# A change to a kernel

A Trainium2 kernel in Tile. Each change is traced through the code before it is run; then its result is given, and at the end why.

## The inputs

From the reference program:

~~~python
kernel_name = 'mk_recurrent_d1_jaxref_r2_9a3359'
_drawn_inputs = setup_inputs
def setup_inputs(seed: int=0):
    np.random.seed(seed)
    _w = jnp.asarray
    def _L0_attn_setup():
        import jax, jax.numpy as jnp
        import numpy as np
        D_MODEL = 512
        N_HEADS = 16
        D_K = D_MODEL // N_HEADS
        WINDOW = 256
        NEG_INF = -1e+30
        key = jax.random.key(seed)
        ks = jax.random.split(key, 9)
        d = D_MODEL
        scale = 0.02
        return {'x': jax.random.normal(ks[0], (1, 1024, d), dtype=jnp.float32), 'Wq': jax.random.normal(ks[1], (d, d), dtype=jnp.float32) * scale, 'bq': jax.random.normal(ks[2], (d,), dtype=jnp.float32) * scale, 'Wk': jax.random.normal(ks[3], (d, d), dtype=jnp.float32) * scale, 'bk': jax.random.normal(ks[4], (d,), dtype=jnp.float32) * scale, 'Wv': jax.random.normal(ks[5], (d, d), dtype=jnp.float32) * scale, 'bv': jax.random.normal(ks[6], (d,), dtype=jnp.float32) * scale, 'Wo': jax.random.normal(ks[7], (d, d), dtype=jnp.float32) * scale, 'bo': jax.random.normal(ks[8], (d,), dtype=jnp.float32) * scale}
    _L0_attn_in = _L0_attn_setup()
    def _L0_ffn_setup():
        import jax, jax.numpy as jnp
        import numpy as np
        MAX_VAL = 100.0
        key = jax.random.key(seed)
        k1, k2, k3 = jax.random.split(key, 3)
        B, S, D_IN, D_OUT = (4, 4096, 512, 512)
        x = jax.random.normal(k1, (B, S, D_IN), dtype=jnp.float32)
        weights = jax.random.normal(k2, (D_OUT, D_IN), dtype=jnp.float32)
        scale = jnp.ones((D_OUT,), dtype=jnp.float32)
        bias = jax.random.normal(k3, (D_OUT,), dtype=jnp.float32)
        return {'x': x, 'weights': weights, 'scale': scale, 'bias': bias}
    _L0_ffn_in = _L0_ffn_setup()
    _d = {'L0_attn_x': _L0_attn_in['x'], 'L0_attn_Wq': _L0_attn_in['Wq'], 'L0_attn_bq': _L0_attn_in['bq'], 'L0_attn_Wk': _L0_attn_in['Wk'], 'L0_attn_bk': _L0_attn_in['bk'], 'L0_attn_Wv': _L0_attn_in['Wv'], 'L0_attn_bv': _L0_attn_in['bv'], 'L0_attn_Wo': _L0_attn_in['Wo'], 'L0_attn_bo': _L0_attn_in['bo'], 'L0_ffn_weights': _L0_ffn_in['weights'], 'L0_ffn_scale': _L0_ffn_in['scale'], 'L0_ffn_bias': _L0_ffn_in['bias']}
    _x0 = _d['L0_attn_x']
    _d['L0_attn_x'] = jax.random.normal(jax.random.fold_in(jax.random.key(seed), 1), (8, 1024, 512), dtype=_x0.dtype)
    del _x0
    return _d
def setup_inputs(seed=0):
    import zlib
    import numpy as np
    out = dict(_drawn_inputs(seed))
    spreads = {'L0_ffn_scale': (1.0, 0.2)}
    factors = {'L0_attn_bq': 22.212, 'L0_attn_bk': 64.0, 'L0_ffn_bias': 3.253}
    for name, (base, spread) in spreads.items():
        noise = np.random.default_rng([zlib.crc32(name.encode()), seed]).standard_normal(out[name].shape)
        drawn = base * np.exp(spread * noise) if base else spread * noise
        out[name] = jnp.asarray(drawn.astype(out[name].dtype))
    for name, factor in factors.items():
        out[name] = (out[name] * factor).astype(out[name].dtype)
    return out
~~~

## The kernel

This version passes the check below.

~~~python
import math
from contextlib import ExitStack
import concourse.bass as bass
import concourse.tile as tile
from concourse import mybir
from concourse.masks import make_causal_mask, make_identity
from concourse._compat import with_exitstack
F32 = mybir.dt.float32
AF = mybir.ActivationFunctionType
ALU = mybir.AluOpType
P = 128
B = 8
L = 1024
D = 512
H = 16
DK = D // H
WINDOW = 256
NT = L // P
NC = D // P
NK = NT // 2
EPS = 1e-5
MAX_VAL = 100.0
MASKED = 1e30
assert WINDOW == 2 * P
@with_exitstack
def tile_gated_window_attention(
    ctx: ExitStack,
    tc: tile.TileContext,
    x: bass.AP,
    wq: bass.AP,
    bq: bass.AP,
    wk: bass.AP,
    bk: bass.AP,
    wv: bass.AP,
    bv: bass.AP,
    wo: bass.AP,
    bo: bass.AP,
    fw: bass.AP,
    fscale: bass.AP,
    fbias: bass.AP,
    out: bass.AP,
):
    nc = tc.nc
    PSUM = bass.MemoryType.PSUM
    const = ctx.enter_context(tc.tile_pool(name="const", bufs=1))
    xpool = ctx.enter_context(tc.tile_pool(name="xpool", bufs=12))
    seq = ctx.enter_context(tc.tile_pool(name="seq", bufs=1))
    heads = ctx.enter_context(tc.tile_pool(name="heads", bufs=2))
    probs = ctx.enter_context(tc.tile_pool(name="probs", bufs=8))
    probsT = ctx.enter_context(tc.tile_pool(name="probsT", bufs=3))
    tmp = ctx.enter_context(tc.tile_pool(name="tmp", bufs=6))
    small = ctx.enter_context(tc.tile_pool(name="small", bufs=6))
    ps_s = ctx.enter_context(tc.tile_pool(name="ps_s", bufs=2, space=PSUM))
    ps_t = ctx.enter_context(tc.tile_pool(name="ps_t", bufs=3, space=PSUM))
    ps_a = ctx.enter_context(tc.tile_pool(name="ps_a", bufs=1, space=PSUM))
    def bank(name):
        return ps_t.tile([P, 512], F32, tag="bank", name=name)
    def temp(name):
        return tmp.tile([P, 512], F32, tag="tmp", name=name)
    copies = [0]
    def evacuate(dst, src):
        copies[0] += 1
        if copies[0] % 2:
            nc.vector.tensor_copy(dst, src)
        else:
            nc.scalar.copy(dst, src)
    xt = {}
    def load_x(b, it):
        t = xpool.tile([P, D], F32, tag="x", name=f"x_{b}_{it}")
        nc.sync.dma_start(t, x[b, it * P : (it + 1) * P, :])
        xt[b, it] = t
    for it in range(4):
        load_x(0, it)
    ident = const.tile([P, P], F32, name="ident")
    make_identity(nc, ident)
    neg_half = const.tile([P, 4], F32, name="neg_half")
    nc.gpsimd.memset(neg_half, -0.5)
    mask = const.tile([P, 2, NK, P], F32, name="mask")
    nc.gpsimd.memset(mask[:, 0], 0.0)
    make_causal_mask(nc, mask[:, 1, 0, :], MASKED)
    for k in range(1, NK):
        nc.gpsimd.tensor_copy(mask[:, 1, k, :], mask[:, 1, 0, :])
    bq_c = const.tile([P, NC], F32, name="bq_c")
    bk_c = const.tile([P, NC], F32, name="bk_c")
    with nc.allow_non_contiguous_dma(reason="two 2 KiB bias vectors, once"):
        nc.scalar.dma_start(bq_c, bq.rearrange("(c p) -> p c", p=P))
        nc.scalar.dma_start(bk_c, bk.rearrange("(c p) -> p c", p=P))
    rows = {}
    for name, src in (("bv", bv), ("bo", bo), ("fscale", fscale), ("fbias", fbias)):
        t = const.tile([P, D], F32, name=f"{name}_r")
        nc.scalar.dma_start(t, src.partition_broadcast(P))
        rows[name] = t
    wT = {}
    def load_weight(name, src):
        stage = []
        for half in range(2):
            t = probs.tile([P, 2, D], F32, tag="p", name=f"{name}_{half}")
            nc.scalar.dma_start(
                t, src[half * 2 * P : (half + 1) * 2 * P, :].rearrange("(o p) d -> p o d", p=P)
            )
            stage.append(t)
        dst = const.tile([P, NC, D], F32, name=f"{name}T")
        for c in range(NC):
            ps = bank(f"{name}T_{c}")
            for o in range(NC):
                nc.tensor.transpose(
                    ps[:, o * P : (o + 1) * P],
                    stage[o // 2][:, o % 2, c * P : (c + 1) * P],
                    ident,
                )
            if name == "fw":
                nc.vector.tensor_scalar(dst[:, c, :], ps, 0.0, 2.0, ALU.is_ge, ALU.mult)
                nc.vector.tensor_scalar(dst[:, c, :], dst[:, c, :], -1.0, None, ALU.add)
            else:
                evacuate(dst[:, c, :], ps)
        wT[name] = dst
    for name, src in (("wv", wv), ("fw", fw), ("wq", wq), ("wk", wk), ("wo", wo)):
        load_weight(name, src)
    xnT = {}
    def layer_norm(b, its):
        if b not in xnT:
            xnT[b] = seq.tile([P, NC, L], F32, tag="xnT", name=f"xnT_{b}")
        n = len(its)
        mv = small.tile([P, 4, 2], F32, tag="mv", name=f"mv_{b}_{its[0]}")
        for i, it in enumerate(its):
            st = small.tile([P, 6], F32, tag="st", name=f"st_{b}_{it}")
            nc.vector.bn_stats(st, xt[b, it])
            nc.vector.bn_aggr(mv[:, i, :], st)
        rstd = small.tile([P, 4], F32, tag="rstd", name=f"rstd_{b}_{its[0]}")
        nc.vector.tensor_scalar(rstd[:, :n], mv[:, :n, 1], EPS, None, ALU.add)
        nc.gpsimd.tensor_tensor(rstd[:, :n], rstd[:, :n], neg_half[:, :n], ALU.pow)
        for i, it in enumerate(its):
            xn = temp(f"xn_{b}_{it}")
            nc.vector.tensor_scalar(
                xn, xt[b, it], mv[:, i, 0:1], rstd[:, i : i + 1], ALU.subtract, ALU.mult
            )
            ps = bank(f"xnT_ps_{b}_{it}")
            for c in range(NC):
                nc.tensor.transpose(
                    ps[:, c * P : (c + 1) * P], xn[:, c * P : (c + 1) * P], ident
                )
            evacuate(
                xnT[b][:, :, it * P : (it + 1) * P],
                ps.rearrange("p (c t) -> p c t", c=NC),
            )
    vt, gt, qt, kt = {}, {}, {}, {}
    def project_tokens(ps, b, it, w):
        for c in range(NC):
            nc.tensor.matmul(
                ps,
                lhsT=xnT[b][:, c, it * P : (it + 1) * P],
                rhs=w[:, c, :],
                start=(c == 0),
                stop=(c == NC - 1),
            )
    def values(b):
        v = seq.tile([P, NT, D], F32, tag="v", name=f"v_{b}")
        for it in range(NT):
            ps = bank(f"v_ps_{b}_{it}")
            project_tokens(ps, b, it, wT["wv"])
            nc.vector.tensor_tensor(v[:, it, :], ps, rows["bv"], ALU.add)
        vt[b] = v
    def gates(b):
        g = seq.tile([P, NT, D], F32, tag="g", name=f"g_{b}")
        for it in range(NT):
            ps = bank(f"y_ps_{b}_{it}")
            project_tokens(ps, b, it, wT["fw"])
            y = temp(f"y_{b}_{it}")
            nc.vector.tensor_tensor(y, ps, rows["fscale"], ALU.mult)
            nc.gpsimd.tensor_tensor(y, y, rows["fbias"], ALU.add)
            nc.vector.tensor_scalar(y, y, MAX_VAL, -MAX_VAL, ALU.min, ALU.max)
            e = temp(f"e_{b}_{it}")
            nc.vector.scalar_tensor_tensor(e, y, -1.0, y, ALU.mult, ALU.min)
            nc.scalar.activation(e, e, AF.Exp)
            nc.vector.scalar_tensor_tensor(g[:, it, :], y, 0.0, e, ALU.is_ge, ALU.max)
            nc.vector.tensor_scalar(e, e, 1.0, None, ALU.add)
            nc.vector.reciprocal(e, e)
            nc.gpsimd.tensor_tensor(e, y, e, ALU.mult)
            nc.gpsimd.tensor_tensor(g[:, it, :], g[:, it, :], e, ALU.mult)
        gt[b] = g
    def queries_keys(b, g):
        q = heads.tile([P, L], F32, tag="qa", name=f"q_{b}_{g}", bufs=5)
        k = heads.tile([P, L], F32, tag="k", name=f"k_{b}_{g}")
        for dst, w, bias in ((q, wT["wq"], bq_c), (k, wT["wk"], bk_c)):
            for half in range(2):
                cols = slice(half * 512, (half + 1) * 512)
                ps = bank(f"qk_ps_{b}_{g}_{half}")
                for c in range(NC):
                    nc.tensor.matmul(
                        ps,
                        lhsT=w[:, c, g * P : (g + 1) * P],
                        rhs=xnT[b][:, c, cols],
                        start=(c == 0),
                        stop=(c == NC - 1),
                    )
                if dst is q:
                    nc.vector.tensor_scalar(
                        q[:, cols], ps, bias[:, g : g + 1], -1.0 / math.sqrt(DK),
                        ALU.add, ALU.mult,
                    )
                else:
                    nc.scalar.activation(
                        k[:, cols], ps, AF.Identity, bias=bias[:, g : g + 1], scale=1.0
                    )
        qt[b, g] = q
        kt[b, g] = k.rearrange("p (t two j) -> p two t j", two=2, j=P)
    aT = {}
    class Group:
        def __init__(self, b, g, c):
            self.b, self.g, self.c = b, g, c
            self.njt = NK * (1 + c)
            self.sums = small.tile([P, NK, 4], F32, tag="sums", name=f"sums_{b}_{g}_{c}")
            self.av = None
    def scores(grp, pt, h, k):
        b, g, c, njt = grp.b, grp.g, grp.c, grp.njt
        it = 2 * k + c
        hs = slice(h * DK, (h + 1) * DK)
        ps = ps_s.tile([P, 2, 512], F32, tag="s", name=f"s_{b}_{g}_{c}_{h}_{k}")
        for par in range(1 + c):
            nc.tensor.matmul(
                ps[:, par, :],
                lhsT=qt[b, g][hs, it * P : (it + 1) * P],
                rhs=kt[b, g][hs, par, :, :],
                start=True,
                stop=True,
            )
        low = small.tile([P, 1], F32, tag="low", name=f"low_{b}_{g}_{c}_{h}_{k}")
        n = njt * P
        nc.vector.tensor_tensor_reduce(
            out=pt[:, :n],
            in0=ps.rearrange("p a j -> p (a j)")[:, :n],
            in1=mask.rearrange("p a t j -> p (a t j)")[:, 2 * NK * P - n :],
            scale=1.0,
            scalar=3.0e38,
            op0=ALU.add,
            op1=ALU.min,
            accum_out=low,
        )
        nc.scalar.activation(
            pt[:, :n], pt[:, :n], AF.Exp, bias=low, scale=-1.0,
            accum_out=grp.sums[:, k, h : h + 1],
        )
    def transpose_probs(unit, slot):
        grp, hp, kp, pts = unit
        ps = bank(f"pT_ps_{grp.b}_{grp.g}_{grp.c}_{hp}_{kp}_{slot}")
        for hh in range(2):
            for kk in range(2):
                o = (hh * 2 + kk) * P
                nc.tensor.transpose(
                    ps[:, o : o + P], pts[hh, kk][:, slot * P : (slot + 1) * P], ident
                )
        pT = probsT.tile([P, 512], F32, tag="pT", name=f"pT_{grp.b}_{grp.g}_{grp.c}_{hp}_{kp}_{slot}")
        evacuate(pT, ps)
        return pT
    def attend(unit, slot, pT):
        grp, hp, kp, _ = unit
        b, g, c = grp.b, grp.g, grp.c
        if grp.av is None:
            grp.av = ps_a.tile([P, 512], F32, tag="av", name=f"av_{b}_{g}_{c}")
        jt = 2 * (slot % NK) + slot // NK
        for hh in range(2):
            h = 2 * hp + hh
            nc.tensor.matmul(
                grp.av[h * DK : (h + 1) * DK, kp * 256 : (kp + 1) * 256],
                lhsT=vt[b][:, jt, g * P + h * DK : g * P + (h + 1) * DK],
                rhs=pT[:, hh * 256 : (hh + 1) * 256],
                start=(slot == 0),
                stop=(slot == grp.njt - 1),
            )
    def normalise(grp):
        b, g, c = grp.b, grp.g, grp.c
        if (b, g) not in aT:
            aT[b, g] = heads.tile([P, L], F32, tag="qa", name=f"aT_{b}_{g}", bufs=5)
        r = temp(f"r_{b}_{g}_{c}")
        nc.vector.reciprocal(
            r.rearrange("p (n d) -> p n d", d=DK),
            grp.sums.rearrange("p k h -> p (k h)").unsqueeze(2).to_broadcast([P, NK * 4, DK]),
        )
        ps = bank(f"rT_ps_{b}_{g}_{c}")
        for k in range(NK):
            nc.tensor.transpose(ps[:, k * P : (k + 1) * P], r[:, k * P : (k + 1) * P], ident)
        rT = temp(f"rT_{b}_{g}_{c}")
        nc.scalar.copy(rT, ps)
        nc.vector.tensor_tensor(aT[b, g][:, c * 512 : (c + 1) * 512], grp.av, rT, ALU.mult)
    pending = []
    ready = []
    def drain_ready():
        while ready:
            unit, slot, pT, last = ready.pop(0)
            attend(unit, slot, pT)
            if last:
                normalise(unit[0])
    def drain_pending(count):
        for _ in range(min(count, len(pending))):
            unit, slot, last = pending.pop(0)
            ready.append((unit, slot, transpose_probs(unit, slot), last))
    def attention(b, g, c):
        grp = Group(b, g, c)
        for hp in range(2):
            for kp in range(2):
                pts = {}
                per_step = -(-len(pending) // 4)
                for kk in range(2):
                    for hh in range(2):
                        pt = probs.tile(
                            [P, L], F32, tag="p", name=f"p_{b}_{g}_{c}_{hp}_{kp}_{hh}_{kk}"
                        )
                        pts[hh, kk] = pt
                        scores(grp, pt, 2 * hp + hh, 2 * kp + kk)
                        drain_ready()
                        drain_pending(per_step)
                unit = (grp, hp, kp, pts)
                end = hp == 1 and kp == 1
                for slot in range(grp.njt):
                    pending.append((unit, slot, end and slot == grp.njt - 1))
    def flush():
        while pending or ready:
            drain_pending(2)
            drain_ready()
    def output(b, it):
        ps = bank(f"o_ps_{b}_{it}")
        col = (it % 2) * 512 + (it // 2) * P
        for g in range(NC):
            nc.tensor.matmul(
                ps,
                lhsT=aT[b, g][:, col : col + P],
                rhs=wT["wo"][:, g, :],
                start=(g == 0),
                stop=(g == NC - 1),
            )
        s = temp(f"s_{b}_{it}")
        nc.vector.tensor_tensor(s, ps, rows["bo"], ALU.add)
        nc.gpsimd.tensor_tensor(s, s, gt[b][:, it, :], ALU.mult)
        nc.gpsimd.tensor_tensor(s, s, xt[b, it], ALU.add)
        nc.sync.dma_start(out[b, it * P : (it + 1) * P, :], s)
    for it in range(4, NT):
        load_x(0, it)
    layer_norm(0, [0, 1, 2, 3])
    layer_norm(0, [4, 5, 6, 7])
    for b in range(B):
        more = b + 1 < B
        if more:
            for it in range(4):
                load_x(b + 1, it)
        values(b)
        gates(b)
        queries_keys(b, 0)
        for g in range(NC):
            attention(b, g, 0)
            if g + 1 < NC:
                queries_keys(b, g + 1)
            elif more:
                layer_norm(b + 1, [0, 1, 2, 3])
            attention(b, g, 1)
        flush()
        for it in range(NT):
            output(b, it)
            if more and it < 4:
                load_x(b + 1, 4 + it)
        if more:
            layer_norm(b + 1, [4, 5, 6, 7])
_INS = [
    "L0_attn_x",
    "L0_attn_Wq",
    "L0_attn_bq",
    "L0_attn_Wk",
    "L0_attn_bk",
    "L0_attn_Wv",
    "L0_attn_bv",
    "L0_attn_Wo",
    "L0_attn_bo",
    "L0_ffn_weights",
    "L0_ffn_scale",
    "L0_ffn_bias",
]
_OUTS = [((B, L, D), "float32")]
def kernel(**inputs):
    import numpy as _np
    import concourse.bacc as _bacc
    import concourse.tile as _tile
    from concourse import mybir as _mybir
    from concourse.bass_utils import run_bass_kernel_spmd as _run
    nc = _bacc.Bacc("TRN2", target_bir_lowering=False, num_devices=1)
    arrays, args = {}, []
    for name in _INS:
        a = _np.ascontiguousarray(inputs[name])
        arrays[f"in_{name}_dram"] = a
        args.append(
            nc.dram_tensor(
                f"in_{name}_dram", a.shape, _mybir.dt.from_np(a.dtype), kind="ExternalInput"
            ).ap()
        )
    for i, (shape, dtype) in enumerate(_OUTS):
        dt = _mybir.dt.from_np(_np.dtype(dtype))
        args.append(nc.dram_tensor(f"out_{i}_dram", shape, dt, kind="ExternalOutput").ap())
    with _tile.TileContext(nc) as tc:
        tile_gated_window_attention(tc, *args)
    r = _run(nc, [arrays], core_ids=[0])
    got = tuple(r.results[0][f"out_{i}_dram"] for i in range(len(_OUTS)))
    return got[0]
~~~

## The check

Each version is built for the chip and then run in the instruction-level simulator with its race detector on. The run must end, and the outputs must be finite and agree with the reference within bounds. A version can fail by a data race, a semaphore race, a deadlock, NaN or inf, wrong values, a read of memory that it has not written, or a refusal by the build. The simulator fills memory that was never written with NaN and refuses most reads of bytes that still belong to an earlier tile. Tile gives a tile its slot at its first write; tiles of one tag take their slots in the order in which the code first writes them, while other ready work may be reordered; a deadlock over slots is found when the kernel is built.

## Change 1, to the kernel above

~~~diff
--- before.py
+++ after.py
@@ -3,11 +3,13 @@
 import concourse.bass as bass
 import concourse.tile as tile
 from concourse import mybir
-from concourse.masks import make_causal_mask, make_identity
+from concourse.masks import make_identity
 from concourse._compat import with_exitstack
 F32 = mybir.dt.float32
+BF16 = mybir.dt.bfloat16
 AF = mybir.ActivationFunctionType
 ALU = mybir.AluOpType
+AX = mybir.AxisListType
 P = 128
 B = 8
 L = 1024
@@ -17,11 +19,29 @@
 WINDOW = 256
 NT = L // P
 NC = D // P
-NK = NT // 2
+NH = P // DK
+HALF = 512
 EPS = 1e-5
 MAX_VAL = 100.0
-MASKED = 1e30
-assert WINDOW == 2 * P
+MASKED = -1e30
+LOWEST = -3.0e38
+SCALE = 1.0 / math.sqrt(DK)
+NW = L // WINDOW
+MT = P // NW
+assert MT == 32 and DK == 32 and NW == 4
+S_QUADS = [
+    [(4, 0, 512)],
+    [(5, 0, 512)],
+    [(6, 0, 512)],
+    [(7, 0, 512)],
+    [(7, 512, 1024)],
+    [(4, 512, 640), (6, 512, 896)],
+    [(5, 512, 768), (1, 0, 256)],
+    [(3, 0, 512)],
+    [(0, 0, 128), (2, 0, 384)],
+]
+T_QUADS = [(1, [0]), (1, [1]), (1, [2]), (1, [3]), (1, [4]), (1, [5, 7]), (1, [6]),
+           (0, [0]), (0, [1, 3]), (0, [2])]
 @with_exitstack
 def tile_gated_window_attention(
     ctx: ExitStack,
@@ -42,21 +62,75 @@
 ):
     nc = tc.nc
     PSUM = bass.MemoryType.PSUM
-    const = ctx.enter_context(tc.tile_pool(name="const", bufs=1))
-    xpool = ctx.enter_context(tc.tile_pool(name="xpool", bufs=12))
-    seq = ctx.enter_context(tc.tile_pool(name="seq", bufs=1))
-    heads = ctx.enter_context(tc.tile_pool(name="heads", bufs=2))
-    probs = ctx.enter_context(tc.tile_pool(name="probs", bufs=8))
-    probsT = ctx.enter_context(tc.tile_pool(name="probsT", bufs=3))
-    tmp = ctx.enter_context(tc.tile_pool(name="tmp", bufs=6))
-    small = ctx.enter_context(tc.tile_pool(name="small", bufs=6))
-    ps_s = ctx.enter_context(tc.tile_pool(name="ps_s", bufs=2, space=PSUM))
-    ps_t = ctx.enter_context(tc.tile_pool(name="ps_t", bufs=3, space=PSUM))
-    ps_a = ctx.enter_context(tc.tile_pool(name="ps_a", bufs=1, space=PSUM))
-    def bank(name):
-        return ps_t.tile([P, 512], F32, tag="bank", name=name)
+    def pool(name, bufs, **kw):
+        return ctx.enter_context(tc.tile_pool(name=name, bufs=bufs, **kw))
+    const = pool("const", 1)
+    xpool = pool("xpool", 4)
+    xres = pool("xres", 3)
+    seq = pool("seq", 3)
+    vpool = pool("vpool", 12)
+    qk = pool("qk", 2)
+    heads = pool("heads", 5)
+    probs = pool("probs", 3)
+    tmp = pool("tmp", 5)
+    parts = pool("parts", 2)
+    rows_p = pool("rows", 2)
+    small = pool("small", 4)
+    spill = pool("spill", 2, space=bass.MemoryType.DRAM)
+    ps_q = pool("ps_q", 1, space=PSUM)
+    ps_a = pool("ps_a", 1, space=PSUM)
+    ps_t = pool("ps_t", 2, space=PSUM)
+    def bank(name, dtype=F32, n=512):
+        return ps_t.tile([P, n], dtype, tag="bank", name=name)
     def temp(name):
-        return tmp.tile([P, 512], F32, tag="tmp", name=name)
+        return tmp.tile([P, D], F32, tag="tmp", name=name)
+    def tokens(a, b, it):
+        return a[b].rearrange("(w m) d -> m w d", w=NW)[it * MT : (it + 1) * MT]
+    xt = {}
+    def load_x(b, it):
+        t = xpool.tile([P, D], F32, tag="x", name=f"x_{b}_{it}")
+        nc.sync.dma_start(t, tokens(x, b, it))
+        xt[b, it] = t
+    for it in range(4):
+        load_x(0, it)
+    ident = const.tile([P, P], F32, name="ident")
+    make_identity(nc, ident)
+    identb = const.tile([P, P], BF16, name="identb")
+    nc.vector.tensor_copy(identb, ident)
+    neg_half = const.tile([P, 4], F32, name="neg_half")
+    nc.gpsimd.memset(neg_half, -0.5)
+    ones = const.tile([P, DK], F32, name="ones")
+    nc.gpsimd.memset(ones, 1.0)
+    neg1 = const.tile([P, P], BF16, name="neg1")
+    nc.gpsimd.memset(neg1, -1.0)
+    after = const.tile([P, P], BF16, name="after")
+    place_of = const.tile([P, P], BF16, name="place_of")
+    stage = const.tile([P, P], F32, name="stage")
+    nc.gpsimd.memset(after, 0.0)
+    nc.gpsimd.memset(stage, 0.0)
+    for h in range(NH):
+        nc.vector.tensor_copy(
+            stage[h * MT : (h + 1) * MT, :].rearrange("r (m w) -> r m w", w=NW),
+            ident[h * MT : (h + 1) * MT, h * MT : (h + 1) * MT].unsqueeze(2).to_broadcast([MT, MT, NW]),
+        )
+        rows = after[h * MT : (h + 1) * MT, :].rearrange("r (m w) -> r m w", w=NW)
+        nc.gpsimd.affine_select(
+            out=rows, in_=rows, compare_op=ALU.is_ge, fill=MASKED, base=0,
+            pattern=[[-1, MT], [0, NW]], channel_multiplier=1,
+        )
+    nc.vector.tensor_copy(place_of, stage)
+    bq_c = const.tile([P, NC], F32, name="bq_c")
+    bk_c = const.tile([P, NC], F32, name="bk_c")
+    bv_c = const.tile([P, NC], F32, name="bv_c")
+    with nc.allow_non_contiguous_dma(reason="three 2 KiB bias vectors, once"):
+        for t, src in ((bq_c, bq), (bk_c, bk), (bv_c, bv)):
+            nc.scalar.dma_start(t, src.rearrange("(c p) -> p c", p=P))
+    rows = {}
+    for name, src in (("bo", bo), ("fscale", fscale), ("fbias", fbias)):
+        t = const.tile([P, D], F32, name=f"{name}_r")
+        nc.scalar.dma_start(t, src.partition_broadcast(P))
+        rows[name] = t
+    wT = {}
     copies = [0]
     def evacuate(dst, src):
         copies[0] += 1
@@ -64,62 +138,31 @@
             nc.vector.tensor_copy(dst, src)
         else:
             nc.scalar.copy(dst, src)
-    xt = {}
-    def load_x(b, it):
-        t = xpool.tile([P, D], F32, tag="x", name=f"x_{b}_{it}")
-        nc.sync.dma_start(t, x[b, it * P : (it + 1) * P, :])
-        xt[b, it] = t
-    for it in range(4):
-        load_x(0, it)
-    ident = const.tile([P, P], F32, name="ident")
-    make_identity(nc, ident)
-    neg_half = const.tile([P, 4], F32, name="neg_half")
-    nc.gpsimd.memset(neg_half, -0.5)
-    mask = const.tile([P, 2, NK, P], F32, name="mask")
-    nc.gpsimd.memset(mask[:, 0], 0.0)
-    make_causal_mask(nc, mask[:, 1, 0, :], MASKED)
-    for k in range(1, NK):
-        nc.gpsimd.tensor_copy(mask[:, 1, k, :], mask[:, 1, 0, :])
-    bq_c = const.tile([P, NC], F32, name="bq_c")
-    bk_c = const.tile([P, NC], F32, name="bk_c")
-    with nc.allow_non_contiguous_dma(reason="two 2 KiB bias vectors, once"):
-        nc.scalar.dma_start(bq_c, bq.rearrange("(c p) -> p c", p=P))
-        nc.scalar.dma_start(bk_c, bk.rearrange("(c p) -> p c", p=P))
-    rows = {}
-    for name, src in (("bv", bv), ("bo", bo), ("fscale", fscale), ("fbias", fbias)):
-        t = const.tile([P, D], F32, name=f"{name}_r")
-        nc.scalar.dma_start(t, src.partition_broadcast(P))
-        rows[name] = t
-    wT = {}
     def load_weight(name, src):
-        stage = []
+        st = probs.tile([P, NC, D], F32, tag="p", name=f"{name}_st")
         for half in range(2):
-            t = probs.tile([P, 2, D], F32, tag="p", name=f"{name}_{half}")
             nc.scalar.dma_start(
-                t, src[half * 2 * P : (half + 1) * 2 * P, :].rearrange("(o p) d -> p o d", p=P)
-            )
-            stage.append(t)
-        dst = const.tile([P, NC, D], F32, name=f"{name}T")
+                st[:, half * 2 : half * 2 + 2, :],
+                src[half * 2 * P : (half + 1) * 2 * P, :].rearrange("(o p) d -> p o d", p=P),
+            )
+        dst = const.tile([P, NC, D], BF16 if name == "fw" else F32, name=f"{name}T")
         for c in range(NC):
             ps = bank(f"{name}T_{c}")
             for o in range(NC):
                 nc.tensor.transpose(
-                    ps[:, o * P : (o + 1) * P],
-                    stage[o // 2][:, o % 2, c * P : (c + 1) * P],
-                    ident,
+                    ps[:, o * P : (o + 1) * P], st[:, o, c * P : (c + 1) * P], ident
                 )
             if name == "fw":
-                nc.vector.tensor_scalar(dst[:, c, :], ps, 0.0, 2.0, ALU.is_ge, ALU.mult)
-                nc.vector.tensor_scalar(dst[:, c, :], dst[:, c, :], -1.0, None, ALU.add)
+                sg = temp(f"sign_{c}")
+                nc.vector.tensor_scalar(sg, ps, 0.0, 2.0, ALU.is_ge, ALU.mult)
+                nc.vector.tensor_scalar(dst[:, c, :], sg, -1.0, None, ALU.add)
+            elif name == "wo":
+                nc.vector.tensor_scalar(dst[:, c, :], ps, 0.5, None, ALU.mult)
             else:
                 evacuate(dst[:, c, :], ps)
         wT[name] = dst
-    for name, src in (("wv", wv), ("fw", fw), ("wq", wq), ("wk", wk), ("wo", wo)):
-        load_weight(name, src)
     xnT = {}
     def layer_norm(b, its):
-        if b not in xnT:
-            xnT[b] = seq.tile([P, NC, L], F32, tag="xnT", name=f"xnT_{b}")
         n = len(its)
         mv = small.tile([P, 4, 2], F32, tag="mv", name=f"mv_{b}_{its[0]}")
         for i, it in enumerate(its):
@@ -130,235 +173,350 @@
         nc.vector.tensor_scalar(rstd[:, :n], mv[:, :n, 1], EPS, None, ALU.add)
         nc.gpsimd.tensor_tensor(rstd[:, :n], rstd[:, :n], neg_half[:, :n], ALU.pow)
         for i, it in enumerate(its):
+            half = it // 4
+            if (b, half) not in xnT:
+                xnT[b, half] = seq.tile([P, NC, HALF], F32, tag="xnT", name=f"xnT_{b}_{half}")
             xn = temp(f"xn_{b}_{it}")
             nc.vector.tensor_scalar(
-                xn, xt[b, it], mv[:, i, 0:1], rstd[:, i : i + 1], ALU.subtract, ALU.mult
+                xn, xt.pop((b, it)), mv[:, i, 0:1], rstd[:, i : i + 1], ALU.subtract, ALU.mult
             )
             ps = bank(f"xnT_ps_{b}_{it}")
             for c in range(NC):
                 nc.tensor.transpose(
                     ps[:, c * P : (c + 1) * P], xn[:, c * P : (c + 1) * P], ident
                 )
-            evacuate(
-                xnT[b][:, :, it * P : (it + 1) * P],
+            nc.scalar.copy(
+                xnT[b, half][:, :, (it % 4) * P : (it % 4 + 1) * P],
                 ps.rearrange("p (c t) -> p c t", c=NC),
             )
-    vt, gt, qt, kt = {}, {}, {}, {}
-    def project_tokens(ps, b, it, w):
+    def xn_cols(b, it):
+        return xnT[b, it // 4][:, :, (it % 4) * P : (it % 4 + 1) * P]
+    vt, qt, kt, gd = {}, {}, {}, {}
+    def values(b, it):
+        ps = bank(f"v_ps_{b}_{it}")
+        xc = xn_cols(b, it)
         for c in range(NC):
             nc.tensor.matmul(
-                ps,
-                lhsT=xnT[b][:, c, it * P : (it + 1) * P],
-                rhs=w[:, c, :],
-                start=(c == 0),
-                stop=(c == NC - 1),
-            )
-    def values(b):
-        v = seq.tile([P, NT, D], F32, tag="v", name=f"v_{b}")
-        for it in range(NT):
-            ps = bank(f"v_ps_{b}_{it}")
-            project_tokens(ps, b, it, wT["wv"])
-            nc.vector.tensor_tensor(v[:, it, :], ps, rows["bv"], ALU.add)
-        vt[b] = v
-    def gates(b):
-        g = seq.tile([P, NT, D], F32, tag="g", name=f"g_{b}")
-        for it in range(NT):
-            ps = bank(f"y_ps_{b}_{it}")
-            project_tokens(ps, b, it, wT["fw"])
-            y = temp(f"y_{b}_{it}")
-            nc.vector.tensor_tensor(y, ps, rows["fscale"], ALU.mult)
-            nc.gpsimd.tensor_tensor(y, y, rows["fbias"], ALU.add)
-            nc.vector.tensor_scalar(y, y, MAX_VAL, -MAX_VAL, ALU.min, ALU.max)
-            e = temp(f"e_{b}_{it}")
-            nc.vector.scalar_tensor_tensor(e, y, -1.0, y, ALU.mult, ALU.min)
-            nc.scalar.activation(e, e, AF.Exp)
-            nc.vector.scalar_tensor_tensor(g[:, it, :], y, 0.0, e, ALU.is_ge, ALU.max)
-            nc.vector.tensor_scalar(e, e, 1.0, None, ALU.add)
-            nc.vector.reciprocal(e, e)
-            nc.gpsimd.tensor_tensor(e, y, e, ALU.mult)
-            nc.gpsimd.tensor_tensor(g[:, it, :], g[:, it, :], e, ALU.mult)
-        gt[b] = g
-    def queries_keys(b, g):
-        q = heads.tile([P, L], F32, tag="qa", name=f"q_{b}_{g}", bufs=5)
-        k = heads.tile([P, L], F32, tag="k", name=f"k_{b}_{g}")
-        for dst, w, bias in ((q, wT["wq"], bq_c), (k, wT["wk"], bk_c)):
-            for half in range(2):
-                cols = slice(half * 512, (half + 1) * 512)
-                ps = bank(f"qk_ps_{b}_{g}_{half}")
-                for c in range(NC):
+                ps, lhsT=xc[:, c, :], rhs=wT["wv"][:, c, :], start=(c == 0), stop=(c == NC - 1)
+            )
+        vt[b, it] = vpool.tile([P, D], F32, tag="v", name=f"v_{b}_{it}")
+        nc.scalar.copy(vt[b, it], ps)
+    def queries_keys(b, g, half):
+        if (b, g) not in qt:
+            qt[b, g] = qk.tile([P, L], F32, tag="q", name=f"q_{b}_{g}")
+            kt[b, g] = qk.tile([P, L], F32, tag="k", name=f"k_{b}_{g}")
+        for dst, w, bias in ((qt[b, g], wT["wq"], bq_c), (kt[b, g], wT["wk"], bk_c)):
+            ps = bank(f"qk_ps_{b}_{g}_{half}")
+            for c in range(NC):
+                nc.tensor.matmul(
+                    ps,
+                    lhsT=w[:, c, g * P : (g + 1) * P],
+                    rhs=xnT[b, half][:, c, :],
+                    start=(c == 0),
+                    stop=(c == NC - 1),
+                )
+            nc.scalar.activation(
+                dst[:, half * HALF : (half + 1) * HALF], ps, AF.Identity,
+                bias=bias[:, g : g + 1], scale=1.0,
+            )
+    def gate(b, it):
+        xc = xn_cols(b, it)
+        x1 = parts.tile([P, NC, P], BF16, tag="x1", name=f"x1_{b}_{it}")
+        x2 = parts.tile([P, NC, P], BF16, tag="x2", name=f"x2_{b}_{it}")
+        x3 = parts.tile([P, NC, P], BF16, tag="x3", name=f"x3_{b}_{it}")
+        rest = parts.tile([P, NC, P], F32, tag="rest", name=f"rest_{b}_{it}", bufs=1)
+        nc.vector.tensor_copy(x1, xc)
+        nc.gpsimd.tensor_tensor(rest, xc, x1, ALU.subtract)
+        nc.vector.tensor_copy(x2, rest)
+        nc.gpsimd.tensor_tensor(x3, rest, x2, ALU.subtract)
+        ps = bank(f"y_ps_{b}_{it}")
+        for i, part in enumerate((x1, x2, x3)):
+            for c in range(NC):
+                nc.tensor.matmul(
+                    ps, lhsT=part[:, c, :], rhs=wT["fw"][:, c, :],
+                    start=(i == 0 and c == 0), stop=(i == 2 and c == NC - 1),
+                )
+        y = temp(f"y_{b}_{it}")
+        nc.vector.tensor_tensor(y, ps, rows["fscale"], ALU.mult)
+        nc.gpsimd.tensor_tensor(y, y, rows["fbias"], ALU.add)
+        nc.vector.tensor_scalar(y, y, MAX_VAL, -MAX_VAL, ALU.min, ALU.max)
+        t = temp(f"t_{b}_{it}")
+        nc.scalar.activation(t, y, AF.Tanh, scale=0.5)
+        nc.vector.scalar_tensor_tensor(t, t, 1.0, y, ALU.add, ALU.mult)
+        if b not in gd:
+            gd[b] = spill.tile([NT, P, D], F32, tag="g", name=f"g_{b}")
+        nc.sync.dma_start(gd[b][it], t)
+    mt_sets = []
+    for s in range(2):
+        t = const.tile([P, NT, P], BF16, name=f"mt_{s}")
+        nc.gpsimd.memset(t, 0.0)
+        pm = const.tile([P, 2, NT, NH], F32, name=f"pm_{s}")
+        nc.gpsimd.memset(pm, LOWEST)
+        mt_sets.append((t, pm))
+    shift = {}
+    def quad(name):
+        return ps_q.tile([P, NH, 512], F32, tag="quad", name=name)
+    def head_rows(h):
+        return slice(h * DK, (h + 1) * DK)
+    def maxima_quad(b, g, n):
+        sc = quad(f"s_{b}_{g}_{n}")
+        _, pm = mt_sets[g % 2]
+        at = 0
+        for i, lo, hi in S_QUADS[n]:
+            own = lo <= i * P < hi
+            w = hi - lo
+            for h in range(NH):
+                nc.tensor.matmul(
+                    sc[:, h, at : at + w],
+                    lhsT=qt[b, g][head_rows(h), i * P : (i + 1) * P],
+                    rhs=kt[b, g][head_rows(h), lo:hi],
+                    start=(at == 0),
+                    stop=not own,
+                    skip_group_check=True,
+                )
+            if own:
+                for h in range(NH):
                     nc.tensor.matmul(
-                        ps,
-                        lhsT=w[:, c, g * P : (g + 1) * P],
-                        rhs=xnT[b][:, c, cols],
-                        start=(c == 0),
-                        stop=(c == NC - 1),
+                        sc[:, h, at + w - P : at + w],
+                        lhsT=place_of[head_rows(h), :],
+                        rhs=after[head_rows(h), :],
+                        start=False,
+                        stop=True,
+                        skip_group_check=True,
                     )
-                if dst is q:
-                    nc.vector.tensor_scalar(
-                        q[:, cols], ps, bias[:, g : g + 1], -1.0 / math.sqrt(DK),
-                        ALU.add, ALU.mult,
+            at += w
+        at = 0
+        for i, lo, hi in S_QUADS[n]:
+            w = hi - lo
+            nc.vector.tensor_reduce(
+                pm[:, 0 if lo == 0 else 1, i, :], sc[:, :, at : at + w], AX.X, ALU.max
+            )
+            at += w
+    def shift_rows(b, g, half):
+        mt, pm = mt_sets[g % 2]
+        its = slice(half * 4, half * 4 + 4)
+        m = small.tile([P, 4, NH], F32, tag="m", name=f"m_{b}_{g}_{half}")
+        nc.vector.tensor_tensor(m, pm[:, 0, its, :], pm[:, 1, its, :], ALU.max)
+        piece = mt.rearrange("p i (h r) -> p i h r", h=NH)[:, its]
+        nc.vector.tensor_copy(piece[:, :, :, 0], m)
+        nc.vector.tensor_tensor(m, m, piece[:, :, :, 0], ALU.subtract)
+        nc.vector.tensor_copy(piece[:, :, :, 1], m)
+        nc.vector.tensor_tensor(piece[:, :, :, 2], m, piece[:, :, :, 1], ALU.subtract)
+        ps = bank(f"mT_ps_{b}_{g}_{half}", BF16)
+        for i in range(4):
+            nc.tensor.transpose(ps[:, i * P : (i + 1) * P], mt[:, half * 4 + i, :], identb)
+        t = rows_p.tile([P, HALF], BF16, tag=f"shift{half}", name=f"shift_{b}_{g}_{half}")
+        nc.scalar.copy(t, ps)
+        shift[b, g, half] = t
+    def segments(n):
+        f, tiles = T_QUADS[n]
+        at, segs = 0, []
+        for j in tiles:
+            lo = max(j * P - f * HALF, 0)
+            segs.append((j, lo, HALF - lo, at))
+            at += HALF - lo
+        return f, segs, at
+    def probs_quad(b, g, n):
+        f, segs, total = segments(n)
+        sc = quad(f"t_{b}_{g}_{n}")
+        for k, (j, lo, w, at) in enumerate(segs):
+            q0 = f * HALF + lo
+            for h in range(NH):
+                nc.tensor.matmul(
+                    sc[:, h, at : at + w],
+                    lhsT=kt[b, g][head_rows(h), j * P : (j + 1) * P],
+                    rhs=qt[b, g][head_rows(h), q0 : q0 + w],
+                    start=(k == 0),
+                    stop=False,
+                    skip_group_check=True,
+                )
+        for j, lo, w, at in segs:
+            if j * P >= f * HALF:
+                for h in range(NH):
+                    nc.tensor.matmul(
+                        sc[:, h, at : at + P],
+                        lhsT=after[head_rows(h), :],
+                        rhs=place_of[head_rows(h), :],
+                        start=False,
+                        stop=False,
+                        skip_group_check=True,
                     )
-                else:
-                    nc.scalar.activation(
-                        k[:, cols], ps, AF.Identity, bias=bias[:, g : g + 1], scale=1.0
+            for h in range(NH):
+                r = slice(h * DK, h * DK + 3)
+                nc.tensor.matmul(
+                    sc[:, h, at : at + w],
+                    lhsT=neg1[r, :],
+                    rhs=shift[b, g, f][r, lo : lo + w],
+                    start=False,
+                    stop=True,
+                    skip_group_check=True,
+                )
+        pt = probs.tile([P, NH, 512], F32, tag="p", name=f"p_{b}_{g}_{n}")
+        nc.scalar.activation(pt[:, :, :total], sc[:, :, :total], AF.Exp, scale=SCALE)
+        return pt
+    acc = {}
+    aT = {}
+    def attend_quad(b, g, n, pt):
+        f, segs, _ = segments(n)
+        first = n == 0 or T_QUADS[n - 1][0] != f
+        last = n == len(T_QUADS) - 1 or T_QUADS[n + 1][0] != f
+        if first:
+            acc[b, g, f] = (
+                ps_a.tile([P, HALF], F32, tag="av", name=f"av_{b}_{g}_{f}"),
+                ps_a.tile([P, HALF], F32, tag="sum", name=f"sum_{b}_{g}_{f}"),
+            )
+        av, sums = acc[b, g, f]
+        for k, (j, lo, w, at) in enumerate(segs):
+            for dst, of in ((av, vt[b, j]), (sums, None)):
+                for h in range(NH):
+                    nc.tensor.matmul(
+                        dst[head_rows(h), lo : lo + w],
+                        lhsT=ones if of is None else of[:, g * P + h * DK : g * P + (h + 1) * DK],
+                        rhs=pt[:, h, at : at + w],
+                        start=(first and k == 0),
+                        stop=(last and k == len(segs) - 1),
+                        skip_group_check=True,
                     )
-        qt[b, g] = q
-        kt[b, g] = k.rearrange("p (t two j) -> p two t j", two=2, j=P)
-    aT = {}
-    class Group:
-        def __init__(self, b, g, c):
-            self.b, self.g, self.c = b, g, c
-            self.njt = NK * (1 + c)
-            self.sums = small.tile([P, NK, 4], F32, tag="sums", name=f"sums_{b}_{g}_{c}")
-            self.av = None
-    def scores(grp, pt, h, k):
-        b, g, c, njt = grp.b, grp.g, grp.c, grp.njt
-        it = 2 * k + c
-        hs = slice(h * DK, (h + 1) * DK)
-        ps = ps_s.tile([P, 2, 512], F32, tag="s", name=f"s_{b}_{g}_{c}_{h}_{k}")
-        for par in range(1 + c):
-            nc.tensor.matmul(
-                ps[:, par, :],
-                lhsT=qt[b, g][hs, it * P : (it + 1) * P],
-                rhs=kt[b, g][hs, par, :, :],
-                start=True,
-                stop=True,
-            )
-        low = small.tile([P, 1], F32, tag="low", name=f"low_{b}_{g}_{c}_{h}_{k}")
-        n = njt * P
-        nc.vector.tensor_tensor_reduce(
-            out=pt[:, :n],
-            in0=ps.rearrange("p a j -> p (a j)")[:, :n],
-            in1=mask.rearrange("p a t j -> p (a t j)")[:, 2 * NK * P - n :],
-            scale=1.0,
-            scalar=3.0e38,
-            op0=ALU.add,
-            op1=ALU.min,
-            accum_out=low,
-        )
-        nc.scalar.activation(
-            pt[:, :n], pt[:, :n], AF.Exp, bias=low, scale=-1.0,
-            accum_out=grp.sums[:, k, h : h + 1],
-        )
-    def transpose_probs(unit, slot):
-        grp, hp, kp, pts = unit
-        ps = bank(f"pT_ps_{grp.b}_{grp.g}_{grp.c}_{hp}_{kp}_{slot}")
-        for hh in range(2):
-            for kk in range(2):
-                o = (hh * 2 + kk) * P
-                nc.tensor.transpose(
-                    ps[:, o : o + P], pts[hh, kk][:, slot * P : (slot + 1) * P], ident
-                )
-        pT = probsT.tile([P, 512], F32, tag="pT", name=f"pT_{grp.b}_{grp.g}_{grp.c}_{hp}_{kp}_{slot}")
-        evacuate(pT, ps)
-        return pT
-    def attend(unit, slot, pT):
-        grp, hp, kp, _ = unit
-        b, g, c = grp.b, grp.g, grp.c
-        if grp.av is None:
-            grp.av = ps_a.tile([P, 512], F32, tag="av", name=f"av_{b}_{g}_{c}")
-        jt = 2 * (slot % NK) + slot // NK
-        for hh in range(2):
-            h = 2 * hp + hh
-            nc.tensor.matmul(
-                grp.av[h * DK : (h + 1) * DK, kp * 256 : (kp + 1) * 256],
-                lhsT=vt[b][:, jt, g * P + h * DK : g * P + (h + 1) * DK],
-                rhs=pT[:, hh * 256 : (hh + 1) * 256],
-                start=(slot == 0),
-                stop=(slot == grp.njt - 1),
-            )
-    def normalise(grp):
-        b, g, c = grp.b, grp.g, grp.c
-        if (b, g) not in aT:
-            aT[b, g] = heads.tile([P, L], F32, tag="qa", name=f"aT_{b}_{g}", bufs=5)
-        r = temp(f"r_{b}_{g}_{c}")
-        nc.vector.reciprocal(
-            r.rearrange("p (n d) -> p n d", d=DK),
-            grp.sums.rearrange("p k h -> p (k h)").unsqueeze(2).to_broadcast([P, NK * 4, DK]),
-        )
-        ps = bank(f"rT_ps_{b}_{g}_{c}")
-        for k in range(NK):
-            nc.tensor.transpose(ps[:, k * P : (k + 1) * P], r[:, k * P : (k + 1) * P], ident)
-        rT = temp(f"rT_{b}_{g}_{c}")
-        nc.scalar.copy(rT, ps)
-        nc.vector.tensor_tensor(aT[b, g][:, c * 512 : (c + 1) * 512], grp.av, rT, ALU.mult)
-    pending = []
-    ready = []
-    def drain_ready():
-        while ready:
-            unit, slot, pT, last = ready.pop(0)
-            attend(unit, slot, pT)
-            if last:
-                normalise(unit[0])
-    def drain_pending(count):
-        for _ in range(min(count, len(pending))):
-            unit, slot, last = pending.pop(0)
-            ready.append((unit, slot, transpose_probs(unit, slot), last))
-    def attention(b, g, c):
-        grp = Group(b, g, c)
-        for hp in range(2):
-            for kp in range(2):
-                pts = {}
-                per_step = -(-len(pending) // 4)
-                for kk in range(2):
-                    for hh in range(2):
-                        pt = probs.tile(
-                            [P, L], F32, tag="p", name=f"p_{b}_{g}_{c}_{hp}_{kp}_{hh}_{kk}"
-                        )
-                        pts[hh, kk] = pt
-                        scores(grp, pt, 2 * hp + hh, 2 * kp + kk)
-                        drain_ready()
-                        drain_pending(per_step)
-                unit = (grp, hp, kp, pts)
-                end = hp == 1 and kp == 1
-                for slot in range(grp.njt):
-                    pending.append((unit, slot, end and slot == grp.njt - 1))
-    def flush():
-        while pending or ready:
-            drain_pending(2)
-            drain_ready()
+        if last:
+            if (b, g) not in aT:
+                aT[b, g] = heads.tile([P, L], F32, tag="a", name=f"aT_{b}_{g}")
+            r = temp(f"r_{b}_{g}_{f}")
+            for s in range(2):
+                cols = slice(s * 256, (s + 1) * 256)
+                nc.vector.reciprocal(r[:, cols], sums[:, cols])
+            nc.vector.tensor_tensor(aT[b, g][:, f * HALF : (f + 1) * HALF], av, r, ALU.mult)
+    back = {}
+    def fetch_back(b, it):
+        g = xres.tile([P, D], F32, tag="gb", name=f"gb_{b}_{it}")
+        nc.sync.dma_start(g, gd[b][it])
+        xr = xres.tile([P, D], F32, tag="xb", name=f"xb_{b}_{it}")
+        nc.sync.dma_start(xr, tokens(x, b, it))
+        back[b, it] = g, xr
     def output(b, it):
         ps = bank(f"o_ps_{b}_{it}")
-        col = (it % 2) * 512 + (it // 2) * P
         for g in range(NC):
             nc.tensor.matmul(
                 ps,
-                lhsT=aT[b, g][:, col : col + P],
+                lhsT=aT[b, g][:, it * P : (it + 1) * P],
                 rhs=wT["wo"][:, g, :],
                 start=(g == 0),
                 stop=(g == NC - 1),
             )
+        gb, xr = back.pop((b, it))
         s = temp(f"s_{b}_{it}")
         nc.vector.tensor_tensor(s, ps, rows["bo"], ALU.add)
-        nc.gpsimd.tensor_tensor(s, s, gt[b][:, it, :], ALU.mult)
-        nc.gpsimd.tensor_tensor(s, s, xt[b, it], ALU.add)
-        nc.sync.dma_start(out[b, it * P : (it + 1) * P, :], s)
+        nc.gpsimd.tensor_tensor(s, s, gb, ALU.mult)
+        nc.gpsimd.tensor_tensor(s, s, xr, ALU.add)
+        nc.sync.dma_start(tokens(out, b, it), s)
+    def beside(b, g):
+        todo = []
+        more = b + 1 < B
+        def outputs(first, count):
+            for it in range(first, first + count):
+                todo.append(lambda it=it: output(b - 1, it))
+        def gates(first, count):
+            for it in range(first, first + count):
+                todo.append(lambda it=it: gate(b, it))
+        def projections(bb, gg):
+            for half in range(2):
+                todo.append(lambda half=half: queries_keys(bb, gg, half))
+        if b > 0:
+            n = 4 if more else 2
+            first = g * n
+            if first < NT:
+                for it in range(first, first + n):
+                    fetch_back(b - 1, it) if it < first + 2 else None
+                for k in range(n):
+                    it = first + k
+                    def one(it=it, k=k):
+                        output(b - 1, it)
+                        if k + 2 < n:
+                            fetch_back(b - 1, it + 2)
+                    todo.append(one)
+        if g < 2:
+            gates(g * 4, 4) if more else gates(g * 2, 2)
+            projections(b, g + 2)
+        else:
+            if not more:
+                gates(g * 2, 2)
+            else:
+                if g == 2:
+                    for s in range(2):
+                        its = [4 * s, 4 * s + 1, 4 * s + 2, 4 * s + 3]
+                        todo.append(lambda its=its: (layer_norm(b + 1, its), [load_x(b + 1, i) for i in range(4, 8) if its[0] == 0]))
+                projections(b + 1, g - 2)
+                for it in range((g - 2) * 4, (g - 2) * 4 + 4):
+                    todo.append(lambda it=it: values(b + 1, it))
+                if g == 1:
+                    pass
+        return todo
+    load_weight("wq", wq)
+    layer_norm(0, [0, 1, 2, 3])
     for it in range(4, NT):
         load_x(0, it)
-    layer_norm(0, [0, 1, 2, 3])
+    load_weight("wk", wk)
     layer_norm(0, [4, 5, 6, 7])
+    for half in range(2):
+        queries_keys(0, 0, half)
+    load_weight("wv", wv)
+    for n in range(len(S_QUADS)):
+        maxima_quad(0, 0, n)
+        if n == 0:
+            for it in range(NT):
+                values(0, it)
+        if n == 3:
+            for half in range(2):
+                queries_keys(0, 1, half)
+            load_weight("fw", fw)
+        if n == 6:
+            shift_rows(0, 0, 1)
+            load_weight("wo", wo)
+    shift_rows(0, 0, 0)
+    bvb = probs.tile([P, NC, P], F32, tag="p", name="bvb")
+    nc.vector.tensor_copy(bvb, bv_c.unsqueeze(2).to_broadcast([P, NC, P]))
+    ps = bank("bo_ps")
+    for c in range(NC):
+        nc.tensor.matmul(
+            ps, lhsT=bvb[:, c, :], rhs=wT["wo"][:, c, :], start=(c == 0), stop=(c == NC - 1)
+        )
+    nc.vector.scalar_tensor_tensor(rows["bo"], rows["bo"], 0.5, ps, ALU.mult, ALU.add)
+    NQ = len(T_QUADS)
+    held = None
     for b in range(B):
-        more = b + 1 < B
-        if more:
-            for it in range(4):
-                load_x(b + 1, it)
-        values(b)
-        gates(b)
-        queries_keys(b, 0)
         for g in range(NC):
-            attention(b, g, 0)
-            if g + 1 < NC:
-                queries_keys(b, g + 1)
-            elif more:
-                layer_norm(b + 1, [0, 1, 2, 3])
-            attention(b, g, 1)
-        flush()
-        for it in range(NT):
-            output(b, it)
-            if more and it < 4:
-                load_x(b + 1, 4 + it)
-        if more:
-            layer_norm(b + 1, [4, 5, 6, 7])
+            nxt = (b, g + 1) if g + 1 < NC else (b + 1, 0)
+            if nxt[0] >= B:
+                nxt = None
+            if g == 1 and b + 1 < B:
+                for it in range(4):
+                    load_x(b + 1, it)
+            todo = beside(b, g)
+            done, slots = 0, 2 * NQ
+            def fill(k):
+                nonlocal done
+                while done < len(todo) and done * slots < (k + 1) * len(todo):
+                    todo[done]()
+                    done += 1
+            for n in range(NQ):
+                pt = probs_quad(b, g, n)
+                if held is not None:
+                    attend_quad(*held)
+                held = (b, g, n, pt)
+                fill(2 * n)
+                if nxt is not None and n < len(S_QUADS):
+                    maxima_quad(*nxt, n)
+                    if n == 6:
+                        shift_rows(*nxt, 1)
+                    if n == 8:
+                        shift_rows(*nxt, 0)
+                fill(2 * n + 1)
+    attend_quad(*held)
+    fetch_back(B - 1, 0)
+    fetch_back(B - 1, 1)
+    for it in range(NT):
+        output(B - 1, it)
+        if it + 2 < NT:
+            fetch_back(B - 1, it + 2)
 _INS = [
     "L0_attn_x",
     "L0_attn_Wq",
~~~

### Trace

1. The hunks, in the diff's order.
 - Constants: BF16, `MASKED = -1e30`, `NW = 4`, `MT = 32`, `S_QUADS`, `T_QUADS`.
 - Pools: `heads` 5, `vpool` 12, `qk` 2, `seq` 3, `probs` 3, `xres` 3; PSUM `ps_q` 1, `ps_a` 1, `ps_t` 2; a DRAM `spill`.
 - `tokens` permutes the rows; the new constants include `after`, `place_of`, `neg1`, `ones`.
 - Weights: `fw` becomes BF16 and `wo` is halved. `layer_norm`, `values`, `queries_keys` and `gate` are rewritten.
 - Attention becomes `maxima_quad`, `shift_rows`, `probs_quad` and `attend_quad`.
 - `output` reads `aT`, `gb` and `xb`; `beside` spreads side work over the steps; the main loop is new.

2. PSUM space. A quad is [P, 4, 512] F32, 8 KiB, four banks. `av` and `sum` take two and `bank` takes two. The total is eight of eight.

3. SBUF per partition, in KiB. const is near 49: 36 weights, 6 rows, 4 `mt`, the rest identities, masks and `pm`. Then xpool 8, xres 12, seq 24, vpool 24, qk 16, heads 20, probs 24, tmp 10, parts 8, rows 4, small about 0.6. The sum is near 199.4. The Trainium skill's SBUF page gives about 208 usable on trn2, so it fits.

4. Does the permutation keep the mask? Old code: query tile `it = 2k+c` sees keys whose place within 256 is not later, over all windows. New position in a tile is m*4+w. `after[r, m*4+w]` is -1e30 where m > r, and `place_of[r, m*4+w]` is 1 where m = r. Their product masks keys with a later m. For i = 4 the ranges (0,512) and (512,640) cover all 640 keys, and the mask goes on the last 128 columns. For f = 1, j = 5 and 7: widths 384 and 128, total 512. The same relation holds throughout.

5. Do PSUM groups disturb each other? In `maxima_quad` each head owns one bank, `start=(at == 0)` clears it once, and later columns find clear bits and overwrite. That is the first idiom of the Trainium skill's PSUM page. In `attend_quad` the four heads share a bank but write different 32-partition quadrants, and `first_mm` clears only the quadrant written. Both hold.

6. Is the shift covered? `shift_rows(.., 1)` follows n = 6, by which both ranges of tiles 4 to 7 are reduced; `shift_rows(.., 0)` follows n = 8. `pm[:, 1, 0:4]` keeps the -3e38 fill, which loses every max. The transposes have BF16 input and output. Nothing unwritten is read.

7. Slots of `q`, two. `projections(b, g + 2)` in step (b, g) needs the slot of `q_{b}_{g}`, last read by `probs_quad` n = 9. At b = 0, g = 0 the items come at n = 6 and n = 8, so their banks may be held for a while. The remaining probs quads use the already made shift and need no `bank`, so n = 9 runs and frees the slot. It clears.

8. Slots of `v`, twelve. Eight of b plus four of b+1 fill them at g = 2; in g = 3 `values(b + 1, 4)` is a thirteenth. `v_{b}_4` to `v_{b}_7` are read last in the f = 1 quads, n = 4 to 6, and the f = 0 reads end by n = 9. None of those reads needs a value of b+1 or a new `bank`. No cycle here.

9. Slots of `xnT`, three: (b+1, 1) needs (b, 0), whose readers, the gates and `projections(b, 3)`, end in g = 1. `gd` keeps a DRAM tile for b and one for b-1. `fetch_back` runs at most two ahead of three slots.

10. Slots of `a`, five: `heads = pool("heads", 5)`. Each batch writes four `aT` tiles, each first written when `attend_quad` ends f = 1 (n = 6, issued in n = 7). A tile is freed only after `output(b, 7)`, because every output reads all four g. For b of 1 to 6, `n = 4 if more else 2` gives four outputs in g = 0 and four in g = 1. In g = 1 the list has ten items over twenty slots, so item 3, `output(b-1, 7)`, comes at k = 6, n = 3. `aT_{b}_0` took the fifth slot in g = 0, and `aT_{b}_1` is written in n = 7, after the release. Middle trips work.

11. Last trip, b = 7: `more` is False and n = 2. Outputs of batch 6 are 0, 1 in g = 0; 2, 3 in g = 1; 4, 5 in g = 2; 6, 7 in g = 3. `aT_6_0` to `aT_6_3` hold four slots until `output(6, 7)` in g = 3, and `aT_7_0` takes the fifth. `aT_7_1` is first written in (7, 1), n = 7, and must have a slot then.

12. Can the scheduler bring outputs 4 to 7 forward and close this? Follow what the blocked multiply holds.
 - The final `tensor_tensor(aT[b, g]..., av, r, ALU.mult)` reads `av_7_1_1`, so that bank stays taken. `av_7_1_0`, first written by `attend_quad(7, 1, 7)`, has `ps_a` bufs 1 and cannot start.
 - That leaves `p_7_1_7`, `p_7_1_8` and `p_7_1_9` unread, filling the three `probs` slots.
 - `p_7_2_0` cannot be written, so quad `t_7_2_0` is not freed; `ps_q` has one slot, and `maxima_quad(7, 3, 0)` cannot start.
 - Then `shift_rows(7, 3, 1)`, called at n = 6 of g = 2, has no input for its transpose, so its `mT_ps` tile of tag `bank` is never first written.
 - In g = 2 the four items come at k = 0, 5, 10 and 15, so only outputs 4, 5 and a gate precede that `mT_ps`. Outputs 6 and 7 belong to g = 3, with `bank` tiles after it in the tag's order.
 Tiles of one tag are first written in code order, so `output(6, 7)` cannot overtake. The cycle is: `aT_7_1` awaits `output(6, 7)`, which awaits `mT_ps_7_3_1`, then the quad, the probs tile, the `av` bank, and `aT_7_1` again.

13. Remaining places. GpSimd operands (`rest`, `y`, `s`, the masks) are all SBUF. The bias fold is sound: `bo*0.5` plus bv through the halved `wo`, with gate y*(1+tanh(y/2)) equal to twice y*sigmoid(y). `neg1[r, :]` with three rows contracts at partitions 32h. No other fault appears.

14. Weighing. The arithmetic, flags and space hold; the slot cycle in the last batch depends on no timing, since counts and code order fix it. The forecast is that scheduling stops at batch 7, head group 1, with a deadlock over the `a` slots found at the build.

Verdict before the run: it deadlocks (chance of passing: 5 in 100).

### Result

The version deadlocked.

~~~text
DeadlockException: Deadlock detected!
Tile aT_7_1_16789 (needed by I-16793, InstTensorTensor from kernel.py::387) is waiting for a slot of tag 'a' of pool 'heads' (bufs=5); all of that tag's slots are held by aT_6_0_14131, aT_6_1_14731, aT_6_2_15326, aT_6_3_15781, aT_7_0_16283.
Tile av_7_1_0_16831 (needed by I-16833, InstMatmult from kernel.py::372) is waiting for a slot of tag 'av' of pool 'ps_a' (bufs=1); all of that tag's slots are held by av_7_1_1_16468.
Tile p_7_2_0_16933 (needed by I-16934, InstActivation from kernel.py::355) is waiting for a slot of tag 'p' of pool 'probs' (bufs=3); all of that tag's slots are held by p_7_1_7_16779, p_7_1_8_16829, p_7_1_9_16898.
Tile s_7_3_0_16957 (needed by I-16958, InstMatmult from kernel.py::269) is waiting for a slot of tag 'quad' of pool 'ps_q' (bufs=1); all of that tag's slots are held by t_7_2_0_16924.
Tile x1_7_7_17652 (needed by I-17656, InstTensorCopy from kernel.py::228) is waiting for a slot of tag 'x1' of pool 'parts' (bufs=2); all of that tag's slots are held by x1_7_5_17267, x1_7_6_17564.
Tile gb_7_1_17765 (needed by I-17766, InstDMACopy from kernel.py::391) is waiting for a slot of tag 'gb' of pool 'xres' (bufs=3); all of that tag's slots are held by gb_6_6_17396, gb_6_7_17400, gb_7_0_17761.
Tile xb_7_1_17767 (needed by I-17768, InstDMACopy from kernel.py::393) is waiting for a slot of tag 'xb' of pool 'xres' (bufs=3); all of that tag's slots are held by xb_6_6_17398, xb_6_7_17402, xb_7_0_17763.
If the tiles on a line above must be live at the same time, raise bufs= for their tag or give some of them another tag.
  line 554, in kernel: with _tile.TileContext(nc) as tc:
~~~

## Trying a fix

Steps 11 and 12 found it: `aT_7_1` lacks one of the 5 `a` slots, held by `aT_6_0` to `aT_6_3` and `aT_7_0`. One cure is that `output(6, 7)` precedes it in code; four outputs per step do that, whereas 7 slots would come to near 207 KiB.

~~~diff
--- before.py
+++ after.py
@@ -422,5 +422,5 @@
                 todo.append(lambda half=half: queries_keys(bb, gg, half))
         if b > 0:
-            n = 4 if more else 2
+            n = 4
             first = g * n
             if first < NT:
~~~

In (7, 1) the list now has 8 items over 20 slots, so `output(6, 7)` comes at k = 7, n = 3, before `aT_7_1` at n = 7. Steps g = 2 and 3 skip outputs since `first` is 8 or 12. `fetch_back` follows the middle trips, and no space is added. Projections of (7, 2) fall at n = 7 and 8, as harmless as step 7 found. What remains is a value fault or race that the stopped build hid. Chance of passing: 80 in 100.

The patched version passed the check.

The run confirms that four outputs per step remove the deadlock and that the feared value fault or race does not show; the patched version was not run on a chip. The patch cures the fault. It gives up the spreading of batch 6's outputs over all four head groups of the last batch: g = 2 and 3 there now carry only gates. The alternative of 7 slots, near 207 KiB, was counted and not run.

## Why change 1 failed

The rule comes from the check text: a slot is given at the first write, and tiles of one tag are first written in code order. Every last reader of a tile must therefore be able to run before the write that needs its slot. Before the change, `flush()` and the eight `output` calls closed each batch in code, ahead of the next batch's attention, so all four `aT` tiles could be freed before new ones were written.

On a chip. The build stops while the instructions are being ordered, so no program exists and nothing reaches a chip.

The trace in hindsight. Steps 11 and 12 decided it. One word of step 12 is too wide: `p_7_1_7` to `p_7_1_9` are left unread by the `av` matmuls only. The message lists no wait for `sum_7_1_0` and shows `gb_6_4` and `gb_6_5` released, so outputs 4 and 5 ran; their `s` tiles follow `r_7_1_0` in tag `tmp`, so the `sum` matmuls had read those three tiles. The slots stay held all the same. The `mT_ps` link of step 12 is an inference from code order, which the message does not print. The waits on `x1_7_7`, `gb_7_1` and `xb_7_1` follow from the stall. That the middle batches got through is settled, since the held `aT` tiles are all of batches 6 and 7. The numerical steps 4, 5 and 13 could not be tested by the stopped build; the patched version keeps that arithmetic and passed the check.

To carry over. When a change delays the last readers of a tag's tiles on one branch, such as the final batch, count that branch's live tiles against `bufs` at each new first write. Then check whether those readers sit behind the blocked write, by a dependence or by another tag's code order.
